# A change to a kernel

A Trainium2 kernel in Tile for eight cores. Each change is traced through the code before it is run; then its result is given, and at the end why.

## The inputs

From the reference program:

~~~python
kernel_name = 'mk_macaron_d1_jaxref_r8_9f22a4'
_drawn_inputs = setup_float32
def setup_float32(seed: int=0):
    np.random.seed(seed)
    _w = jnp.asarray
    def _L0_attn_setup():
        import jax, jax.numpy as jnp
        import numpy as np
        N_HEAD = 32
        ROPE_BASE = 10000.0
        def _rope_cos_sin(T, n_elem, dtype):
            theta = 1.0 / ROPE_BASE ** (jnp.arange(0, n_elem, 2, dtype=dtype) / n_elem)
            seq_idx = jnp.arange(T, dtype=dtype)
            idx_theta = jnp.outer(seq_idx, theta)
            idx_theta2 = jnp.concatenate([idx_theta, idx_theta], axis=-1)
            return (jnp.cos(idx_theta2), jnp.sin(idx_theta2))
        def _apply_rope(x, cos, sin):
            d2 = x.shape[-1] // 2
            rot = jnp.concatenate([-x[..., d2:], x[..., :d2]], axis=-1)
            return x * cos + rot * sin
        key = jax.random.key(0)
        k1, k2, k3, k4 = jax.random.split(key, 4)
        B, T, C = (1, 256, 512)
        s_in = 1.0 / np.sqrt(C)
        return {'x': jax.random.normal(k1, (B, T, C), jnp.float32), 'w_attn': jax.random.normal(k2, (3 * C, C), jnp.float32) * s_in, 'w_proj': jax.random.normal(k3, (C, C), jnp.float32) * s_in, 'adapter_wte': jax.random.normal(k4, (10, C), jnp.float32), 'gating': jnp.ones((1,), jnp.float32)}
    _L0_attn_in = _L0_attn_setup()
    def _L0_ffn_setup():
        import jax, jax.numpy as jnp
        import numpy as np
        HIDDEN = 512
        INTER = 1376
        def _ternary_quantize(w):
            scale = jnp.mean(jnp.abs(w))
            return jnp.clip(jnp.round(w / scale), -1.0, 1.0) * scale
        key = jax.random.key(0)
        kx, kg, ku, kd = jax.random.split(key, 4)
        x = jax.random.normal(kx, (2, 256, HIDDEN), dtype=jnp.float32)
        w_gate = _ternary_quantize(jax.random.normal(kg, (INTER, HIDDEN), dtype=jnp.float32) * 0.02)
        w_up = _ternary_quantize(jax.random.normal(ku, (INTER, HIDDEN), dtype=jnp.float32) * 0.02)
        w_down = _ternary_quantize(jax.random.normal(kd, (HIDDEN, INTER), dtype=jnp.float32) * 0.02)
        return {'x': x, 'w_gate': w_gate, 'w_up': w_up, 'w_down': w_down}
    _L0_ffn_in = _L0_ffn_setup()
    _d = {'L0_attn_x': _L0_attn_in['x'], 'L0_attn_w_attn': _L0_attn_in['w_attn'], 'L0_attn_w_proj': _L0_attn_in['w_proj'], 'L0_attn_adapter_wte': _L0_attn_in['adapter_wte'], 'L0_attn_gating': _L0_attn_in['gating'], 'L0_ffn_w_gate': _L0_ffn_in['w_gate'], 'L0_ffn_w_up': _L0_ffn_in['w_up'], 'L0_ffn_w_down': _L0_ffn_in['w_down']}
    _x0 = _d['L0_attn_x']
    _d['L0_attn_x'] = jax.random.normal(jax.random.fold_in(jax.random.key(0), 1), (4, 512, 512), dtype=_x0.dtype)
    del _x0
    return _d
def setup_float32(seed=0):
    import zlib
    import numpy as np
    out = dict(_drawn_inputs(seed))
    spreads = {}
    factors = {}
    for name, (base, spread) in spreads.items():
        noise = np.random.default_rng([zlib.crc32(name.encode()), seed]).standard_normal(out[name].shape)
        drawn = base * np.exp(spread * noise) if base else spread * noise
        out[name] = jnp.asarray(drawn.astype(out[name].dtype))
    for name, factor in factors.items():
        out[name] = (out[name] * factor).astype(out[name].dtype)
    return out
def setup_inputs():
    return {k: jnp.asarray(v).astype(jnp.bfloat16) for k, v in setup_float32(0).items()}
~~~

## The kernel

This version passes the check below. Lines that stand in the diff are not repeated here, as marked.

~~~python
import numpy as np
import ml_dtypes
import concourse.bass as bass
import concourse.tile as tile
from concourse import mybir
from concourse.libnrt import (
    PhysicalAddress,
    get_dma_mask_from_physical,
    logical_to_physical_core_id,
)
BF = mybir.dt.bfloat16
F32 = mybir.dt.float32
I8 = mybir.dt.int8
ALU = mybir.AluOpType
AF = mybir.ActivationFunctionType
AX = mybir.AxisListType
HF = 0.5 - 2.0**-17
I_TILES = [i * 128 for i in range(8)] + [992, 1120, 1248]
def input_shard_spec():
    return {"L0_attn_x": (("core_a", "core_b"), None, None)}
def _consts():
    ident = np.eye(128)
    r = np.arange(128)
    hr, jr = r // 32, r % 32
    rsum = (hr[:, None] == hr[None, :]) & (jr[:, None] % 16 == jr[None, :] % 16)
    dup = (hr[:, None] == hr[None, :]) & (jr[:, None] == jr[None, :] % 16)
    mav = (r[:, None] // 16) == (r[None, :] // 16)
    tri = r[None, :] >= r[:, None]
    sel = np.zeros((128, 128))
    for a in range(10):
        sel[a, a::16] = 1
    mak = np.zeros((128, 4, 16))
    for h in range(4):
        mak[32 * h : 32 * h + 32, h, 0:10] = 1
    ones = np.zeros((128, 2, 32))
    ones[:, 0, 0:16] = 1
    ones[:, 1, 16:32] = 1
    theta = 1.0 / 10000.0 ** (np.arange(0, 16, 2, dtype=np.float32) / np.float32(16))
    ang = np.outer(np.arange(512, dtype=np.float32), theta.astype(np.float32)).astype(np.float32)
    ang = np.concatenate([ang, ang], -1)
    cos, sin = np.cos(ang).T, np.sin(ang).T
    sgn = np.where(np.arange(16) < 8, -1.0, 1.0)[:, None]
    cs = np.tile(np.concatenate([cos, sin * sgn], 0), (4, 1))
    parts = [ident, rsum, dup, mav, tri, sel, mak.reshape(128, 64), ones.reshape(128, 64), cs]
    names = ["ident", "rsum", "dup", "mav", "tri", "sel", "mak", "ones", "cs"]
    offs, o = {}, 0
    for n, p in zip(names, parts):
        offs[n] = (o, o + p.shape[1])
        o += p.shape[1]
    return np.concatenate([p.astype(np.float32) for p in parts], 1).astype(ml_dtypes.bfloat16), offs
def kernel(tc, ins, outs):
    nc = tc.nc
    x, w_attn, w_proj = ins["L0_attn_x"], ins["L0_attn_w_attn"], ins["L0_attn_w_proj"]
    adapter, gating = ins["L0_attn_adapter_wte"], ins["L0_attn_gating"]
    w_gate, w_up, w_down = ins["L0_ffn_w_gate"], ins["L0_ffn_w_up"], ins["L0_ffn_w_down"]
    out = outs[0]
    cdata, coff = _consts()
    cdram = nc.inline_tensor(cdata, name="cdata")
    from contextlib import ExitStack
# ... lines 60 to 66 stand in the diff
        def T(shape, dt=BF, name=None):
            return P.tile(shape, dt, name=name)
        xn_in = [T([128, 2, 4, 128], name=f"xn_in{p}") for p in range(2)]
        y_in = [T([128, 2, 2, 128], name=f"y_in{p}") for p in range(2)]
        every = [T([128, 8, 512], name=f"every{p}") for p in range(2)]
        consts = T([128, cdata.shape[1]], name="consts")
        cid = coff["rsum"][0]
        def C(n, rows=128):
# ... lines 75 to 90 stand in the diff
        def load_gu(i0, i1):
            for w, t in ((w_gate, wgT), (w_up, wuT)):
                nc.sync.dma_start_transpose(out=t[:, :, i0:i1], in_=w[i0:i1, :])
        def load_d(a, n):
            i0 = I_TILES[a]
            nc.sync.dma_start_transpose(out=wdT[:, a : a + n, :], in_=w_down[:, i0 : i0 + n * 128])
        load_gu(0, 256)
        load_gu(256, 768)
        load_d(0, 4)
        load_gu(768, 1376)
# ... lines 101 to 131 stand in the diff
            rs = W.tile([128, 1], F32, name="rs")
            xn = W.tile([128, 512], BF, name="xn")
            nc.vector.bn_stats(out=st[:], in_=src)
# ... lines 135 to 149 stand in the diff
                    for k in range(4):
                        nc.tensor.matmul(
                            ps[:, a, w, :],
                            lhsT=wt[:, k, i0 : i0 + 128],
                            rhs=xnT(k),
                            start=k == 0,
# ... lines 156 to 201 stand in the diff
                        rhs=wdT[:, it, :],
# ... lines 203 to 220 stand in the diff
                shared_outs=[t[:] for t in (*xn_in, *y_in, *every)],
                sems=6,
            )
        )
        def me(arm):
            lg = arm.logical
            base = lg - lg % 8
            phys = lambda r: logical_to_physical_core_id(base + r, arm.node_id_4, trn_type="TRN2")
            return lg % 8, phys
        def masks(ps, pds):
            taken, res = 0, []
            per = 16 // len(pds)
            for pd in pds:
                free = get_dma_mask_from_physical(ps, pd) & ~taken
                mine = [e for e in range(16) if free >> e & 1][:per]
                assert len(mine) == per, (ps, pd, free)
                m = sum(1 << e for e in mine)
                taken |= m
                res.append(m)
            return res
        def transfer(src, dst, pd, mask, sem):
            pa = PhysicalAddress.from_phys(pd)
            return bass.RemoteDMATransfer(
                dma_engine_mask=mask,
                srcs=[src],
                dsts=[bass.Dst(dst, rid=pa.rid, pnc=pa.pnc, write_sem=sem)],
            )
        def pair_send(parts, sem, acquire):
            for arm in tc.SwitchCoreId([mybir.EngineType.Pool], n=128):
                rank, phys = me(arm)
                h = rank % 2
                ps = phys(rank)
                members = [rank - h, rank - h + 1]
                ms = masks(ps, [phys(m) for m in members])
                trs = []
                for dh, (m, mask) in enumerate(zip(members, ms)):
                    src, dst = parts(h, dh)
                    trs.append(transfer(src, dst, phys(m), mask, sem.sem))
# ... lines 259 to 357 stand in the diff
                for g in range(4):
                    nc.tensor.matmul(
                        ps[:, b, 4 * g : 4 * g + 4, :],
                        lhsT=qp[:, g, (2 * p + b) * 128 : (2 * p + b + 1) * 128],
                        rhs=akb[:, g],
                        start=True,
                        stop=True,
                    )
            s = ps[:].rearrange("p b h a -> p (b h) a")[:, :, 0:10]
            mx = W.tile([128, 32], F32, name="amx")
            e = W.tile([128, 32, 10], F32, name="aexp")
            nc.vector.tensor_reduce(out=mx[:], in_=s, axis=AX.X, op=ALU.max)
# ... lines 370 to 511 stand in the diff
                rank, phys = me(arm)
                if rank != 0:
                    ps, pd = phys(rank), phys(0)
                    cc.remote_dma_fused(
                        [transfer(fin[:, p, :], every[p][:, rank], pd, get_dma_mask_from_physical(ps, pd), cc.sems[4 + p].sem)]
                    )
                else:
                    n_eng = sum(bin(get_dma_mask_from_physical(phys(r), phys(0))).count("1") for r in range(1, 8))
                    cc.wait_inc(cc.sems[4 + p], n_eng, acquire=[every[p][:]])
            nc.sync.dma_start(out=out[0, 256 * p : 256 * p + 128, :], in_=fin[:, p, :])
# ... lines 522 to 540 stand in the diff
~~~

## The check

Each version is built for the chip and then run in the instruction-level simulator with its race detector on. The run must end, and the outputs must be finite and agree with the reference within bounds. A version can fail by a data race, a semaphore race, a deadlock, NaN or inf, wrong values, a read of memory that it has not written, or a refusal by the build. The simulator fills memory that was never written with NaN and refuses most reads of bytes that still belong to an earlier tile. Tile gives a tile its slot at its first write; tiles of one tag take their slots in the order in which the code first writes them, while other ready work may be reordered; a deadlock over slots is found when the kernel is built. The race detector takes semaphore waits and drains, with what follows from them, as order. Queue order serves between TensorE's matmuls and transposes, except in the row-tile case below; on another engine it does not order a compute instruction's write after an earlier compute instruction's read, whatever the distance. It also counts as data races, when nothing orders them, two engines on one PSUM bank and 32-partition quadrant, reads included; two matmuls from different row tiles of one tiling mode into one bank and quadrant; and two Pool instructions in which different Q7 cores both read or both write the same 16 partitions, the cores being counted from each operand's start partition. A wait on an engine's compute instruction covers its earlier compute instructions. Most reads of SBUF or PSUM bytes last written under another tensor's name are refused, padding included.

## Change 1, to the kernel above

~~~diff
--- before.py
+++ after.py
@@ -60,7 +60,18 @@
     with ExitStack() as es:
         P = es.enter_context(tc.sbuf_pool(name="persist", bufs=1))
         W = es.enter_context(tc.sbuf_pool(name="work", bufs=2))
-        W3 = es.enter_context(tc.sbuf_pool(name="work3", bufs=3))
+        PR = es.enter_context(tc.sbuf_pool(name="probs", bufs=12))
+        es.enter_context(
+            tc.manual_schedule(
+                engines={
+                    mybir.EngineType.PE,
+                    mybir.EngineType.Activation,
+                    mybir.EngineType.DVE,
+                    mybir.EngineType.Pool,
+                    mybir.EngineType.SP,
+                }
+            )
+        )
         pT = es.enter_context(tc.psum_pool(name="pT", bufs=2))
         pS = es.enter_context(tc.psum_pool(name="pS", bufs=2))
         pC = es.enter_context(tc.psum_pool(name="pC", bufs=2))
@@ -75,16 +86,19 @@
             a, b = coff[n]
             return consts[0:rows, a:b]
         ident = C("ident")
+        wrm = T([128, 512], name="wrm")
+        nc.vector.memset(wrm[:], 0.0)
+        neghalf = T([128, 1], F32, name="neghalf")
+        nc.vector.memset(neghalf[:], -0.5)
+        nhf = T([128, 1], F32, name="nhf")
+        nc.vector.memset(nhf[:], -HF)
+        dummy = T([1, 1], F32, name="dummy")
         ha = nc.scalar.partition_id() % 2
         xt = T([128, 2, 512], name="xt")
         for p in range(2):
             nc.scalar.dma_start(out=xt[:, p, :], in_=x[0, bass.ds(ha * 128 + p * 256, 128), :])
         nc.scalar.dma_start(out=consts[:, 0:cid], in_=cdram[:, 0:cid])
-        nc.scalar.dma_start(out=consts[:, cid:], in_=cdram[:, cid:])
-        ad = T([10, 512], name="ad")
-        nc.scalar.dma_start(out=ad[:], in_=adapter[:, :])
-        gt = T([128, 1], name="gt")
-        nc.scalar.dma_start(out=gt[:], in_=gating.rearrange("(a b) -> a b", a=1).broadcast_to([128, 1]))
+        nc.scalar.activation(out=dummy[:], in_=neghalf[0:1, :], func=AF.Silu)
         wgT = T([128, 4, 1376], name="wgT")
         wuT = T([128, 4, 1376], name="wuT")
         wdT = T([128, 11, 512], name="wdT")
@@ -101,31 +115,19 @@
         load_d(4, 4)
         load_d(8, 3)
         hs = nc.sync.partition_id() % 2
-        waT = T([128, 3, 4, 256], name="waT")
-        for w in range(3):
-            nc.sync.dma_start_transpose(
-                out=waT[:, w, :, :], in_=w_attn[bass.ds(hs * 256 + w * 512, 256), :]
-            )
-        wpT = T([128, 4, 512], name="wpT")
-        last_tr = nc.sync.dma_start_transpose(out=wpT[:], in_=w_proj[:, :])
-        nc.gpsimd.memset(wdT[0:32, 8, :], 0.0)
-        neghalf = T([128, 1], F32, name="neghalf")
-        nc.vector.memset(neghalf[:], -0.5)
-        dummy = T([1, 1], F32, name="dummy")
-        nc.scalar.activation(out=dummy[:], in_=neghalf[0:1, :], func=AF.Silu)
-        cnt = [0]
-        def evac(o, i, eng=None, scale=None):
-            cnt[0] += 1
-            e = eng or ("v" if cnt[0] % 3 else "s")
-            if e == "v":
-                if scale is None:
-                    nc.vector.tensor_copy(out=o, in_=i)
-                else:
-                    nc.vector.tensor_scalar(o, i, scale, None, op0=ALU.mult)
-            elif scale is None:
-                nc.scalar.copy(out=o, in_=i)
-            else:
-                nc.scalar.mul(out=o, in_=i, mul=scale)
+        wa = T([128, 3, 2, 512], name="wa")
+        for w in (1, 2, 0):
+            nc.sync.dma_start(
+                out=wa[:, w],
+                in_=w_attn[bass.ds(hs * 256 + w * 512, 256), :].rearrange("(b p) c -> p b c", p=128),
+            )
+        wp = T([128, 4, 512], name="wp")
+        nc.sync.dma_start(out=wp[:], in_=w_proj.rearrange("(b p) c -> p b c", p=128))
+        nc.sync.dma_start(out=consts[:, cid:], in_=cdram[:, cid:])
+        ad = T([10, 512], name="ad")
+        nc.sync.dma_start(out=ad[:], in_=adapter[:, :])
+        gt = T([128, 1], name="gt")
+        nc.sync.dma_start(out=gt[:], in_=gating.rearrange("(a b) -> a b", a=1).broadcast_to([128, 1]))
         def layernorm_T(src, dst):
             st = W.tile([128, 6], F32, name="st")
             mv = W.tile([128, 2], F32, name="mv")
@@ -135,15 +137,21 @@
             nc.vector.bn_aggr(out=mv[:], in_=st[:])
             nc.vector.tensor_scalar(rs[:], mv[:, 1:2], 1e-5, None, op0=ALU.add)
             nc.gpsimd.tensor_tensor(out=rs[:], in0=rs[:], in1=neghalf[:], op=ALU.pow)
-            nc.vector.tensor_scalar(
-                xn[:], src, mv[:, 0:1], rs[:], op0=ALU.subtract, op1=ALU.mult
-            )
+            yield
+            nc.vector.tensor_scalar(xn[:], src, mv[:, 0:1], rs[:], op0=ALU.subtract, op1=ALU.mult)
             ps = pT.tile([128, 4, 128], BF, name="ptx", tag="pT")
             for k in range(4):
                 nc.tensor.transpose(ps[:, k, :], xn[:, k * 128 : k * 128 + 128], ident)
-            evac(dst, ps[:], "v")
-        def ffn_mm(pool, tag, its, xnT, nt):
-            ps = pool.tile([128, len(its), 2, nt], F32, name="gu", tag=tag)
+            yield
+            nc.vector.tensor_copy(out=dst, in_=ps[:])
+        def run(*gens):
+            gens = list(gens)
+            while gens:
+                for g in list(gens):
+                    if next(g, StopIteration) is StopIteration:
+                        gens.remove(g)
+        def ffn_mm(its, xnT, nt):
+            ps = pS.tile([128, len(its), 2, nt], F32, name="gu", tag="pS")
             for a, it in enumerate(its):
                 i0 = I_TILES[it]
                 for w, wt in enumerate((wgT, wuT)):
@@ -156,46 +164,49 @@
                             stop=k == 3,
                         )
             return ps
-        def ffn_act(ps, its, nt, iq, tanh, pool_clip):
+        def ffn_act(ps, its, nt):
             q = len(its)
             shp = [128, q, nt]
             nm = f"{q * nt}"
             s = W.tile(shp, F32, name="silu", tag="silu" + nm)
             v = W.tile(shp, F32, name="vv", tag="vv" + nm)
-            g, u = ps[:, :, 0, :], ps[:, :, 1, :]
-            if tanh:
-                nc.scalar.activation(out=s[:], in_=g, func=AF.Tanh, scale=1.0 / 256)
-                nc.vector.scalar_tensor_tensor(out=s[:], in0=s[:], scalar=1.0, in1=g, op0=ALU.add, op1=ALU.mult)
-                nc.vector.scalar_tensor_tensor(
-                    out=v[:], in0=s[:], scalar=0.5 / 128, in1=u, op0=ALU.mult, op1=ALU.mult
-                )
-            else:
-                nc.scalar.activation(out=s[:], in_=g, func=AF.Silu, scale=1.0 / 128)
-                nc.vector.tensor_tensor(out=v[:], in0=s[:], in1=u, op=ALU.mult)
             c = W.tile(shp, F32, name="clip", tag="clip" + nm)
             w8 = W.tile(shp, I8, name="w8", tag="w8" + nm)
-            ce = nc.gpsimd if pool_clip else nc.vector
-            ce.tensor_scalar(c[:], v[:], -HF, HF, op0=ALU.max, op1=ALU.min)
-            nc.vector.tensor_tensor(out=w8[:], in0=v[:], in1=c[:], op=ALU.subtract)
-            nc.scalar.mul(out=iq[:, its[0] : its[0] + q, :], in_=w8[:], mul=128.0)
-            return s
-        def ffn_out(ps, resid, dst):
-            c = W.tile([128, 512], F32, name="clip2", tag="clip2")
-            w8 = W.tile([128, 512], I8, name="w82", tag="w82")
-            nc.vector.tensor_scalar(c[:], ps, -HF, HF, op0=ALU.max, op1=ALU.min)
-            nc.vector.tensor_tensor(out=w8[:], in0=ps, in1=c[:], op=ALU.subtract)
+            g, u = ps[:, :, 0, :], ps[:, :, 1, :]
+            nc.scalar.activation(out=s[:], in_=g, func=AF.Silu, scale=1.0 / 128)
+            nc.vector.tensor_tensor(out=v[:], in0=s[:], in1=u, op=ALU.mult)
+            nc.vector.tensor_scalar(c[:], v[:], -HF, 0.0, op0=ALU.add, op1=ALU.max)
+            nc.vector.scalar_tensor_tensor(out=w8[:], in0=v[:], scalar=HF, in1=c[:], op0=ALU.add, op1=ALU.min)
+            return w8
+        def ffn_conv(w8, its, iq):
+            nc.scalar.mul(out=iq[:, its[0] : its[0] + len(its), :], in_=w8[:], mul=128.0)
+        def ffn_out(ps, resid, dst, n=512):
+            c = W.tile([128, n], F32, name="clip2", tag=f"clip2{n}")
+            w8 = W.tile([128, n], I8, name="w82", tag=f"w82{n}")
+            nc.scalar.activation(out=c[:], in_=ps, func=AF.Relu, bias=nhf[:], scale=1.0)
+            nc.vector.scalar_tensor_tensor(out=w8[:], in0=ps, scalar=HF, in1=c[:], op0=ALU.add, op1=ALU.min)
             nc.vector.scalar_tensor_tensor(out=dst, in0=w8[:], scalar=0.5, in1=resid, op0=ALU.mult, op1=ALU.add)
         IT_PAIRS = [[0, 1], [2, 3], [4, 5], [6, 7], [8, 9], [10]]
-        IT_QUADS = [[0, 1, 2, 3], [4, 5, 6, 7], [8, 9, 10]]
+        IT_QUADS = [[0, 1, 2, 3], [4, 5, 6, 7], [8, 9], [10]]
+        warm = pS.tile([128, 512], F32, name="warm", tag="pS")
+        for i in range(12):
+            nc.tensor.matmul(warm[:], lhsT=wrm[:, 0:128], rhs=wrm[:], start=True, stop=True)
         xnT1 = T([128, 4, 2, 128], name="xnT1")
+        run(*[layernorm_T(xt[:, p, :], xnT1[:, :, p, :]) for p in range(2)])
+        nc.gpsimd.memset(every[0][:].bitcast(F32), 0.0)
+        nc.gpsimd.memset(every[1][:].bitcast(F32), 0.0)
+        vz = T([128, 4, 16, 32], name="vz")
+        nc.gpsimd.memset(vz[:].bitcast(F32), 0.0)
+        pa = [T([128, 32, 16], name=f"pa{p}") for p in range(2)]
         for p in range(2):
-            layernorm_T(xt[:, p, :], xnT1[:, :, p, :])
+            nc.gpsimd.memset(pa[p][:].bitcast(F32), 0.0)
+        nc.gpsimd.memset(wdT[0:32, 8, :], 0.0)
         iq1 = T([128, 11, 256], name="iq1")
         x1 = T([128, 2, 512], F32, name="x1")
         acc = [pC.tile([128, 512], F32, name=f"down{t}", tag="pC") for t in range(2)]
         def down1(its):
-            for it in its:
-                for t in range(2):
+            for t in range(2):
+                for it in its:
                     nc.tensor.matmul(
                         acc[t][:],
                         lhsT=iq1[:, it, t * 128 : t * 128 + 128],
@@ -203,18 +214,17 @@
                         start=it == 0,
                         stop=it == 10,
                     )
+        w8s = []
         for i, its in enumerate(IT_PAIRS):
-            ps = ffn_mm(pS, "pS", its, lambda k: xnT1[:, k, :, :], 256)
+            ps = ffn_mm(its, lambda k: xnT1[:, k, :, :], 256)
+            w8s.append(ffn_act(ps, its, 256))
+            if i >= 1:
+                ffn_conv(w8s[i - 1], IT_PAIRS[i - 1], iq1)
             if i >= 2:
                 down1(IT_PAIRS[i - 2])
-            s_last = ffn_act(ps, its, 256, iq1, False, False)
-        nc.scalar.activation(out=dummy[:], in_=s_last[0:1, 0, 0:1], func=AF.Exp)
+        ffn_conv(w8s[5], IT_PAIRS[5], iq1)
         down1(IT_PAIRS[4])
         down1(IT_PAIRS[5])
-        for t in range(2):
-            ffn_out(acc[t][:], xt[:, t, :], x1[:, t, :])
-        for t in every:
-            nc.gpsimd.memset(t[:].bitcast(F32), 0.0)
         cc = es.enter_context(
             tc.collective(
                 replica_groups=[list(range(8))],
@@ -259,99 +269,130 @@
                 cc.remote_dma_fused(trs)
             cc.wait_inc(sem, 16, acquire=[acquire])
         xnT2 = [T([128, 4, 128], name=f"xnT2{p}") for p in range(2)]
-        for p in range(2):
-            layernorm_T(x1[:, p, :], xnT2[p][:])
+        def ln2(p):
+            ffn_out(acc[p][:], xt[:, p, :], x1[:, p, :])
+            yield from layernorm_T(x1[:, p, :], xnT2[p][:])
             pair_send(lambda h, dh: (xnT2[p][:], xn_in[p][:, h]), cc.sems[p], xn_in[p][:])
+            yield
+        run(ln2(0), ln2(1))
+        nc.scalar.activation(out=dummy[:], in_=neghalf[0:1, :], func=AF.Exp)
         wqkT = T([128, 4, 2, 4, 4, 32], name="wqkT")
-        for w in range(2):
-            dst = wqkT[:, :, w].rearrange("p k g h d -> p k (g h) d")
-            sv = waT[:, w].rearrange("p k (h d) -> p k h d", d=16)
-            e = nc.vector.tensor_copy if w == 0 else nc.gpsimd.tensor_copy
-            for k in range(4):
-                e(out=dst[:, k, :, 0:16], in_=sv[:, k])
-                e(out=dst[:, k, :, 16:24], in_=sv[:, k, :, 8:16])
-                e(out=dst[:, k, :, 24:32], in_=sv[:, k, :, 0:8])
-        wvT = waT[:, 2]
+        wvT = T([128, 4, 256], name="wvT")
+        wpT = T([128, 4, 512], name="wpT")
+        def wa_T(w, cp):
+            ps = pS.tile([128, 2, 4, 128], BF, name="ptw", tag="pS")
+            for b in range(2):
+                for k in range(4):
+                    nc.tensor.transpose(ps[:, b, k, :], wa[:, w, b, k * 128 : k * 128 + 128], ident)
+            for b in range(2):
+                if w == 2:
+                    cp(out=wvT[:, :, b * 128 : b * 128 + 128], in_=ps[:, b])
+                    continue
+                dst = wqkT[:, :, w, 2 * b : 2 * b + 2].rearrange("p k g h d -> p k (g h) d")
+                sv = ps[:, b].rearrange("p k (h d) -> p k h d", d=16)
+                cp(out=dst[:, :, :, 0:16], in_=sv)
+                cp(out=dst[:, :, :, 16:24], in_=sv[:, :, :, 8:16])
+                cp(out=dst[:, :, :, 24:32], in_=sv[:, :, :, 0:8])
+        wa_T(1, nc.scalar.copy)
+        wa_T(0, nc.vector.tensor_copy)
+        wa_T(2, nc.scalar.copy)
+        def wp_T():
+            for o in range(2):
+                ps = pT.tile([128, 4, 2, 128], BF, name="ptwp", tag="pT")
+                for b in range(2):
+                    for k in range(4):
+                        nc.tensor.transpose(ps[:, k, b, :], wp[:, 2 * o + b, k * 128 : k * 128 + 128], ident)
+                nc.vector.tensor_copy(
+                    out=wpT[:, :, o * 256 : o * 256 + 256], in_=ps[:].rearrange("p k b o -> p k (b o)")
+                )
+                yield
         adT = T([128, 4, 10], name="adT")
-        ps = pT.tile([128, 4, 16], BF, name="ptad", tag="pT")
-        for kc in range(4):
-            nc.tensor.transpose(ps[:, kc, 0:10], ad[:, kc * 128 : kc * 128 + 128], ident[0:10, 0:10])
-        evac(adT[:], ps[:, :, 0:10], "v")
         ak2 = T([128, 4, 10], name="ak2")
-        psk = pT.tile([128, 4, 10], F32, name="psk", tag="pT")
-        for g in range(4):
+        akb = T([128, 4, 4, 16], name="akb")
+        av = T([10, 256], name="av")
+        avb = T([128, 2, 128], name="avb")
+        def adapter_kv():
+            ps = pT.tile([128, 4, 16], BF, name="ptad", tag="pT")
             for kc in range(4):
-                nc.tensor.matmul(
-                    psk[:, g, :],
-                    lhsT=wqkT[:, kc, 1, g].rearrange("p h d -> p (h d)"),
-                    rhs=adT[:, kc, :],
-                    start=kc == 0,
-                    stop=kc == 3,
+                nc.tensor.transpose(ps[:, kc, 0:10], ad[:, kc * 128 : kc * 128 + 128], ident[0:10, 0:10])
+            nc.vector.tensor_copy(out=adT[:], in_=ps[:, :, 0:10])
+            yield
+            psk = pT.tile([128, 4, 10], F32, name="psk", tag="pT")
+            for g in range(4):
+                for kc in range(4):
+                    nc.tensor.matmul(
+                        psk[:, g, :],
+                        lhsT=wqkT[:, kc, 1, g].rearrange("p h d -> p (h d)"),
+                        rhs=adT[:, kc, :],
+                        start=kc == 0,
+                        stop=kc == 3,
+                    )
+            nc.vector.tensor_copy(out=ak2[:], in_=psk[:])
+            yield
+            psv = pT.tile([128, 256], F32, name="psv", tag="pT")
+            for kc in range(4):
+                nc.tensor.matmul(psv[0:10], lhsT=adT[:, kc, :], rhs=wvT[:, kc], start=kc == 0, stop=kc == 3)
+            nc.vector.tensor_copy(out=av[:], in_=psv[0:10])
+            yield
+            psk2 = pT.tile([128, 4, 10], F32, name="psk2", tag="pT")
+            nc.tensor.matmul(psk2[:], lhsT=C("dup"), rhs=ak2[:], start=True, stop=True)
+            nc.vector.memset(akb[:], 0.0)
+            for g in range(4):
+                nc.vector.tensor_tensor(
+                    out=akb[:, g, :, 0:10],
+                    in0=psk2[:, g, :].unsqueeze(1).broadcast_to([128, 4, 10]),
+                    in1=C("mak").rearrange("p (h a) -> p h a", h=4)[:, :, 0:10],
+                    op=ALU.mult,
                 )
-        evac(ak2[:], psk[:], "v")
-        psk2 = pT.tile([128, 4, 10], F32, name="psk2", tag="pT")
-        nc.tensor.matmul(psk2[:], lhsT=C("dup"), rhs=ak2[:], start=True, stop=True)
-        akb = T([128, 4, 4, 16], name="akb")
-        for g in range(4):
-            nc.vector.memset(akb[:, g], 0.0)
+            yield
+            psv2 = pT.tile([128, 2, 128], F32, name="psv2", tag="pT")
+            nc.tensor.matmul(psv2[:], lhsT=C("sel", 10), rhs=av[:], start=True, stop=True)
             nc.vector.tensor_tensor(
-                out=akb[:, g, :, 0:10],
-                in0=psk2[:, g, :].unsqueeze(1).broadcast_to([128, 4, 10]),
-                in1=C("mak").rearrange("p (h a) -> p h a", h=4)[:, :, 0:10],
-                op=ALU.mult,
-            )
-        psv = pT.tile([128, 256], F32, name="psv", tag="pT")
-        for kc in range(4):
-            nc.tensor.matmul(psv[0:10], lhsT=adT[:, kc, :], rhs=wvT[:, kc], start=kc == 0, stop=kc == 3)
-        av = T([10, 256], name="av")
-        evac(av[:], psv[0:10], "v")
-        psv2 = pT.tile([128, 2, 128], F32, name="psv2", tag="pT")
-        nc.tensor.matmul(psv2[:], lhsT=C("sel", 10), rhs=av[:], start=True, stop=True)
-        avb = T([128, 2, 128], name="avb")
-        nc.vector.tensor_tensor(
-            out=avb[:], in0=psv2[:], in1=C("mav").unsqueeze(1).broadcast_to([128, 2, 128]), op=ALU.mult
-        )
+                out=avb[:], in0=psv2[:], in1=C("mav").unsqueeze(1).broadcast_to([128, 2, 128]), op=ALU.mult
+            )
+            yield
         qp = T([128, 4, 512], name="qp")
         kd = T([128, 4, 512], name="kd")
-        vz = T([128, 4, 16, 32], name="vz")
-        nc.gpsimd.memset(vz[:], 0.0)
-        pa = T([128, 32, 16], name="pa")
-        nc.gpsimd.memset(pa[:], 0.0)
         ones = C("ones").rearrange("p (a b) -> p a b", a=2)
-        def qkv(p):
+        tri = C("tri")
+        yT = [T([128, 2, 2, 128], name=f"yT{p}") for p in range(2)]
+        paT = [T([128, 2, 256], name=f"paT{p}") for p in range(2)]
+        def vproj(p):
             xi = xn_in[p]
-            tok = slice(p * 256, p * 256 + 256)
             for b in range(2):
                 ps = pT.tile([128, 8, 2, 16], F32, name="psv_", tag="pT")
                 for kc in range(4):
-                    nc.tensor.matmul(
-                        ps[:], lhsT=xi[:, b, kc, :], rhs=wvT[:, kc], start=kc == 0, stop=kc == 3
-                    )
-                kb = 2 * p + b
-                dst = vz[:, kb].rearrange("p (a b) d -> p a b d", b=2)
+                    nc.tensor.matmul(ps[:], lhsT=xi[:, b, kc, :], rhs=wvT[:, kc], start=kc == 0, stop=kc == 3)
+                dst = vz[:, 2 * p + b].rearrange("p (a b) d -> p a b d", b=2)
                 for eo in range(2):
-                    evac(dst[:, :, eo, eo * 16 : eo * 16 + 16], ps[:, :, eo, :], "v")
+                    nc.vector.tensor_copy(out=dst[:, :, eo, eo * 16 : eo * 16 + 16], in_=ps[:, :, eo, :])
+                yield
+        def qk(p, gg):
+            xi = xn_in[p]
+            tok = slice(p * 256, p * 256 + 256)
             cs2 = C("cs")[:, tok].unsqueeze(1).broadcast_to([128, 2, 256])
-            for gg in range(0, 4, 2):
-                for w in (1, 0):
-                    ps = pT.tile([128, 2, 256], F32, name="psqk", tag="pT")
-                    for g in range(2):
-                        for kc in range(4):
-                            nc.tensor.matmul(
-                                ps[:, g, :],
-                                lhsT=wqkT[:, kc, w, gg + g].rearrange("p h d -> p (h d)"),
-                                rhs=xi[:, :, kc, :],
-                                start=kc == 0,
-                                stop=kc == 3,
-                            )
-                    if w == 0:
-                        nc.vector.tensor_tensor(out=qp[:, gg : gg + 2, tok], in0=ps[:], in1=cs2, op=ALU.mult)
-                    else:
-                        kr = W.tile([128, 2, 256], BF, name="kr")
-                        nc.vector.tensor_tensor(out=kr[:], in0=ps[:], in1=cs2, op=ALU.mult)
-                        ps2 = pT.tile([128, 2, 256], F32, name="pskd", tag="pT")
-                        nc.tensor.matmul(ps2[:], lhsT=C("rsum"), rhs=kr[:], start=True, stop=True)
-                        nc.scalar.copy(out=kd[:, gg : gg + 2, tok], in_=ps2[:])
+            kr = None
+            for w in (1, 0):
+                ps = pT.tile([128, 2, 256], F32, name="psqk", tag="pT")
+                for g in range(2):
+                    for kc in range(4):
+                        nc.tensor.matmul(
+                            ps[:, g, :],
+                            lhsT=wqkT[:, kc, w, gg + g].rearrange("p h d -> p (h d)"),
+                            rhs=xi[:, :, kc, :],
+                            start=kc == 0,
+                            stop=kc == 3,
+                        )
+                if w == 0:
+                    nc.vector.tensor_tensor(out=qp[:, gg : gg + 2, tok], in0=ps[:], in1=cs2, op=ALU.mult)
+                else:
+                    kr = W.tile([128, 2, 256], BF, name="kr")
+                    nc.vector.tensor_tensor(out=kr[:], in0=ps[:], in1=cs2, op=ALU.mult)
+                yield
+            ps2 = pT.tile([128, 2, 256], F32, name="pskd", tag="pT")
+            nc.tensor.matmul(ps2[:], lhsT=C("rsum"), rhs=kr[:], start=True, stop=True)
+            nc.scalar.copy(out=kd[:, gg : gg + 2, tok], in_=ps2[:])
+            yield
         def adapter_attn(p):
             ps = pT.tile([128, 2, 16, 16], F32, name="psas", tag="pT")
             for b in range(2):
@@ -370,142 +411,135 @@
             nc.vector.tensor_tensor(
                 out=e[:], in0=s, in1=mx[:].unsqueeze(2).broadcast_to([128, 32, 10]), op=ALU.subtract
             )
+            yield
             nc.scalar.activation(out=e[:], in_=e[:], func=AF.Exp, scale=512.0**-0.5)
             sm = W.tile([128, 32], F32, name="asum")
+            yield
             nc.vector.tensor_reduce(out=sm[:], in_=e[:], axis=AX.X, op=ALU.add)
             nc.vector.reciprocal(out=sm[:], in_=sm[:])
             nc.vector.tensor_scalar(sm[:], sm[:], gt[:], None, op0=ALU.mult)
             nc.vector.tensor_tensor(
-                out=pa[:, :, 0:10], in0=e[:], in1=sm[:].unsqueeze(2).broadcast_to([128, 32, 10]), op=ALU.mult
-            )
+                out=pa[p][:, :, 0:10], in0=e[:], in1=sm[:].unsqueeze(2).broadcast_to([128, 32, 10]), op=ALU.mult
+            )
+            yield
             pst = pT.tile([128, 2, 2, 128], BF, name="ptpa", tag="pT")
             for b in range(2):
                 for c in range(2):
                     nc.tensor.transpose(
                         pst[:, c, b, :],
-                        pa[:, b * 16 + c * 8 : b * 16 + c * 8 + 8, :].rearrange("p h a -> p (h a)"),
+                        pa[p][:, b * 16 + c * 8 : b * 16 + c * 8 + 8, :].rearrange("p h a -> p (h a)"),
                         ident,
                     )
-            paT = W.tile([128, 2, 256], BF, name="paT")
-            evac(paT[:], pst[:].rearrange("p c b q -> p c (b q)"), "v")
-            return paT
-        tri = C("tri")
-        def nosync(after, before):
-            tc.add_manual_dep(
-                after.ins,
-                before.ins.name,
-                mybir.DependencyInfo(mybir.DependencyClass.NoSync, mybir.DependencyReason.DATA),
-                reason="accumulation start",
-            )
-        def attention(p, yT):
-            q0 = 256 * p
+            nc.vector.tensor_copy(out=paT[p][:], in_=pst[:].rearrange("p c b q -> p c (b q)"))
+            yield
+        def scores(p, c, m, un):
+            g, hp = 2 * c + m // 2, m % 2
+            tot = un[-1][3] + un[-1][2]
+            ps = pS.tile([128, 2, 512], F32, name="sc", tag="pS")
+            for kb, qs, n, off in un:
+                for hi in range(2):
+                    j = 2 * hp + hi
+                    rows = slice(32 * j, 32 * j + 32)
+                    nc.tensor.matmul(
+                        ps[:, hi, off : off + n],
+                        lhsT=kd[rows, g, kb * 128 : kb * 128 + 128],
+                        rhs=qp[rows, g, 256 * p + qs : 256 * p + qs + n],
+                        start=True,
+                        stop=True,
+                        tile_position=(32 * j, 0),
+                    )
+            pr = PR.tile([128, 2, 512], BF, name="pr")
+            nc.scalar.activation(out=pr[:, :, 0:tot], in_=ps[:, :, 0:tot], func=AF.Exp, scale=0.25)
+            for kb, qs, n, off in un:
+                if kb >= 2 * p:
+                    nc.vector.tensor_tensor(
+                        out=pr[:, :, off : off + 128],
+                        in0=pr[:, :, off : off + 128],
+                        in1=tri.unsqueeze(1).broadcast_to([128, 2, 128]),
+                        op=ALU.mult,
+                    )
+            return pr
+        def pv(p, c, un, prs, nz):
             nkb = 2 * p + 2
-            shapes = (
-                [[(0, 0, 256, 0), (1, 128, 128, 256)]]
-                if p == 0
-                else [[(0, 0, 256, 0), (1, 0, 256, 256)], [(2, 0, 256, 0), (3, 128, 128, 256)]]
-            )
-            state = {}
-            def scores(c, gi, hp, un):
-                g = 2 * c + gi
-                tot = un[-1][3] + un[-1][2]
-                ps = pS.tile([128, 2, 512], F32, name="sc", tag="pS")
-                for kb, qs, n, off in un:
-                    for hi in range(2):
-                        j = 2 * hp + hi
-                        rows = slice(32 * j, 32 * j + 32)
-                        nc.tensor.matmul(
-                            ps[:, hi, off : off + n],
-                            lhsT=kd[rows, g, kb * 128 : kb * 128 + 128],
-                            rhs=qp[rows, g, q0 + qs : q0 + qs + n],
-                            start=True,
-                            stop=True,
-                            tile_position=(32 * j, 0),
-                        )
-                pr = W3.tile([128, 2, 512], BF, name="pr")
-                nc.scalar.activation(out=pr[:, :, 0:tot], in_=ps[:, :, 0:tot], func=AF.Exp, scale=0.25)
-                for kb, qs, n, off in un:
-                    if kb >= 2 * p:
-                        nc.vector.tensor_tensor(
-                            out=pr[:, :, off : off + 128],
-                            in0=pr[:, :, off : off + 128],
-                            in1=tri.unsqueeze(1).broadcast_to([128, 2, 128]),
-                            op=ALU.mult,
-                        )
-                return pr
-            def pv(c, gi, hp, un, pr):
-                if gi == 0 and hp == 0 and un[0][0] == 0:
-                    state["nz"] = pC.tile([128, 2, 256], F32, name="nz", tag="pC")
-                nz = state["nz"]
-                m = 2 * gi + hp
-                rows = slice(32 * m, 32 * m + 32)
-                for kb, qs, n, off in un:
-                    for hi in range(2):
-                        h = 8 * c + 2 * m + hi
-                        for z in range(2):
-                            mm = nc.tensor.matmul(
-                                nz[rows, z, qs : qs + n],
-                                lhsT=ones[:, hi, :] if z else vz[:, kb, h, :],
-                                rhs=pr[:, hi, off : off + n],
+            for kb, qs, n, off in un:
+                for hi in range(2):
+                    for z in range(2):
+                        for m in range(4):
+                            nc.tensor.matmul(
+                                nz[32 * m : 32 * m + 32, z, qs : qs + n],
+                                lhsT=ones[:, hi, :] if z else vz[:, kb, 8 * c + 2 * m + hi, :],
+                                rhs=prs[m][:, hi, off : off + n],
                                 start=kb == 0 and hi == 0 and z == 0,
                                 stop=kb == nkb - 1 and hi == 1,
                                 tile_position=(0, 32 * m),
                                 skip_group_check=True,
                             )
-                            if kb == 0 and hi == 0 and z == 0:
-                                state["first"] = mm
-                            else:
-                                nosync(mm, state["first"])
-            def norm(c):
-                if c == 0:
-                    state["paT"] = adapter_attn(p)
-                nz = state["nz"]
-                ya = pT.tile([128, 256], F32, name="ya", tag="pT")
-                nc.tensor.matmul(ya[:], lhsT=avb[:, c, :], rhs=state["paT"][:, c, :], start=True, stop=True)
-                rz = W.tile([128, 256], F32, name="rz")
-                nc.vector.reciprocal(out=rz[:], in_=nz[:, 1, :])
-                nc.vector.tensor_tensor(out=rz[:], in0=nz[:, 0, :], in1=rz[:], op=ALU.mult)
-                nc.vector.tensor_tensor(
-                    out=yT[:, :, c, :],
-                    in0=rz[:].rearrange("p (b q) -> p b q", b=2),
-                    in1=ya[:].rearrange("p (b q) -> p b q", b=2),
-                    op=ALU.add,
-                )
-            todo = [(c, gi, hp, un) for c in range(2) for gi in range(2) for hp in range(2) for un in shapes]
-            pend = []
+        def norm(p, c, nz):
+            ya = pT.tile([128, 256], F32, name="ya", tag="pT")
+            nc.tensor.matmul(ya[:], lhsT=avb[:, c, :], rhs=paT[p][:, c, :], start=True, stop=True)
+            rz = W.tile([128, 256], F32, name="rz")
+            nc.vector.reciprocal(out=rz[:], in_=nz[:, 1, :])
+            nc.vector.tensor_tensor(out=rz[:], in0=nz[:, 0, :], in1=rz[:], op=ALU.mult)
+            nc.vector.tensor_tensor(
+                out=yT[p][:, :, c, :],
+                in0=rz[:].rearrange("p (b q) -> p b q", b=2),
+                in1=ya[:].rearrange("p (b q) -> p b q", b=2),
+                op=ALU.add,
+            )
+        SHAPES = [
+            [[(0, 0, 256, 0), (1, 128, 128, 256)]],
+            [[(0, 0, 256, 0), (1, 0, 256, 256)], [(2, 0, 256, 0), (3, 128, 128, 256)]],
+        ]
+        batches = [(p, c, un) for p in range(2) for c in range(2) for un in SHAPES[p]]
+        def attention(fill):
+            late, nzs = None, {}
             def flush():
-                u, pr = pend.pop(0)
-                pv(*u, pr)
-                if u[1] == 1 and u[2] == 1 and u[3] is shapes[-1]:
-                    norm(u[0])
-            for u in todo:
-                pr = scores(*u)
-                pend.append((u, pr))
-                if len(pend) > 1:
-                    flush()
+                b, (p, c, un), prs = late
+                if un is SHAPES[p][0]:
+                    nzs[p, c] = pC.tile([128, 2, 256], F32, name="nz", tag="pC")
+                pv(p, c, un, prs, nzs[p, c])
+                if un is SHAPES[p][-1]:
+                    norm(p, c, nzs[p, c])
+                    if c == 1:
+                        send_y(p)
+            for b, (p, c, un) in enumerate(batches):
+                prs = []
+                for m in range(4):
+                    prs.append(scores(p, c, m, un))
+                    fill(b, m)
+                    if m == 1 and late:
+                        flush()
+                late = b, (p, c, un), prs
             flush()
-            return pr
+        def send_y(p):
+            pair_send(lambda h, dh: (yT[p][:, dh], y_in[p][:, h]), cc.sems[2 + p], y_in[p][:])
         x2 = T([128, 2, 512], F32, name="x2")
         fin = T([128, 2, 512], name="fin")
+        xnT3 = [T([128, 4, 128], name=f"xnT3{p}") for p in range(2)]
         def proj_ln(p):
-            pj = pC.tile([128, 512], F32, name="pj", tag="pC")
+            pj = pT.tile([128, 512], F32, name="pj", tag="pT")
             for kc in range(4):
                 nc.tensor.matmul(
                     pj[:], lhsT=y_in[p][:, kc // 2, kc % 2, :], rhs=wpT[:, kc, :], start=kc == 0, stop=kc == 3
                 )
             nc.vector.tensor_tensor(out=x2[:, p, :], in0=pj[:], in1=x1[:, p, :], op=ALU.add)
-            xnT3 = W.tile([128, 4, 128], BF, name="xnT3")
-            layernorm_T(x2[:, p, :], xnT3[:])
-            return xnT3
-        def ffn2(p, xnT3):
+            yield from layernorm_T(x2[:, p, :], xnT3[p][:])
+        def ffn2(p):
             iq2 = W.tile([128, 11, 128], BF, name="iq2")
-            groups = IT_PAIRS if p == 0 else IT_QUADS
-            for its in groups:
-                ps = ffn_mm(pT if p == 0 else pS, "pT" if p == 0 else "pS", its, lambda k: xnT3[:, k, :], 128)
-                ffn_act(ps, its, 128, iq2, p == 0, p == 0)
             ac = pC.tile([128, 512], F32, name="dn2", tag="pC")
-            for it in range(11):
-                nc.tensor.matmul(ac[:], lhsT=iq2[:, it, :], rhs=wdT[:, it, :], start=it == 0, stop=it == 10)
+            def down(its):
+                for it in its:
+                    nc.tensor.matmul(ac[:], lhsT=iq2[:, it, :], rhs=wdT[:, it, :], start=it == 0, stop=it == 10)
+            prev = None
+            for its in IT_QUADS:
+                ps = ffn_mm(its, lambda k: xnT3[p][:, k, :], 128)
+                w8 = ffn_act(ps, its, 128)
+                ffn_conv(w8, its, iq2)
+                if prev:
+                    down(prev)
+                prev = its
+                yield
+            down(prev)
             ffn_out(ac[:], x2[:, p, :], fin[:, p, :])
         def gather(p):
             for arm in tc.SwitchCoreId([mybir.EngineType.Pool], n=128):
@@ -522,19 +556,26 @@
             for r in range(1, 8):
                 t0 = 256 * p + (r % 2) * 128
                 nc.sync.dma_start(out=out[r // 2, t0 : t0 + 128, :], in_=every[p][:, r, :])
-        yT = [T([128, 2, 2, 128], name=f"yT{p}") for p in range(2)]
-        def send_y(p):
-            pair_send(lambda h, dh: (yT[p][:, dh], y_in[p][:, h]), cc.sems[2 + p], y_in[p][:])
-        qkv(0)
-        attention(0, yT[0])
-        qkv(1)
-        send_y(0)
-        last = attention(1, yT[1])
-        xnT3 = proj_ln(0)
-        ffn2(0, xnT3)
-        nc.scalar.activation(out=dummy[:], in_=last[0:1, 0, 0:1], func=AF.Silu)
-        send_y(1)
+        def chain(*gs):
+            for g in gs:
+                yield from g
+        run(adapter_kv())
+        run(qk(0, 0))
+        run(vproj(0))
+        first = chain(qk(0, 2), adapter_attn(0), qk(1, 0), vproj(1), qk(1, 2), wp_T(), adapter_attn(1))
+        nfill = [0]
+        def fill(b, m):
+            n = 2 if b < 2 else 1
+            if b >= 5 and m == 0:
+                run(proj_ln(0))
+            for _ in range(n):
+                next(first, None)
+        attention(fill)
+        for _ in first:
+            pass
+        nc.scalar.activation(out=dummy[:], in_=neghalf[0:1, :], func=AF.Silu)
+        run(ffn2(0))
+        run(proj_ln(1))
         gather(0)
-        xnT3 = proj_ln(1)
-        ffn2(1, xnT3)
+        run(ffn2(1))
         gather(1)
~~~

### Trace

1. Hunks in order.
- Pools: `W3` goes; `PR` (bufs=12) and `tc.manual_schedule` over PE, Activation, DVE, Pool and SP arrive.
- Constants: `wrm`, `neghalf`, `nhf`, `dummy` are early. `consts[:, cid:]`, `ad` and `gt` move to SP.
- Weights: `wa` and `wp` are loaded plainly and transposed later on PE.
- `layernorm_T` is a generator. The clip in `ffn_act`/`ffn_out` is rewritten, and `ffn_conv` is split off.
- Warm matmuls use `pS`. The Pool memsets of `every`, `vz` and `pa` move up.
- FFN 1 is pipelined by one conversion and two down steps. `ln2` is interleaved.
- `wa_T` (pS), `wp_T` (pT) and `adapter_kv` (pT) are added.
- qkv becomes `vproj` and `qk`. `adapter_attn` has four yields and `pa`/`paT` per p. Attention runs in batches with fillers; `pj` moves to pT, `ffn2` to pS.
- The tail is a new order of projections, FFN 2 and gathers.

2. Space. PSUM: the largest pT tile (`psqk`, `psas`, `ptwp`, `pj`) is 2048 bytes, one bank, 2 slots. The largest pS tile (`gu`, `sc`) is 4096 bytes, 2 banks, 2 slots. pC has 2 of one bank. 2+4+2 = 8 banks, which is all. SBUF: persist is about 129,600 bytes (FFN weights 33,280; `every` 16,384; `wqkT` 8,192; `wa`+`wp` 10,240 are the largest). W is about 21,700 × 2 and PR is 2048 × 12 = 24,576. The sum is about 197,600 bytes. The Trainium skill's SBUF page leaves about 208 KiB, so the margin exceeds 5 KiB.

3. Clip arithmetic. New: `c = max(v-HF, 0)`, `w8 = min(v+HF, c)`. v=3 gives c=3-HF and min(3+HF, 3-HF)=3-HF. v=0.2 gives c=0 and min(0.2+HF, 0)=0. v=-3 gives -3+HF. The old `v - clip(v)` gives the same three values. In `ffn_out`, `Relu(ps + nhf)` with `nhf=-HF` is the same c; the bias is a [128,1] fp32 operand. ACT and DVE both read the bank of `acc`, but DVE needs `c` from ACT, so they are ordered. The old tanh path equals silu(g/128)*u, so its removal is neutral.

4. LayerNorm generators. `run` makes round trips: both first parts, then both `ptx` tiles, then both copies. Two live pT tiles meet two slots; `st`, `mv`, `rs`, `xn` have two slots each. In `ln2`, Pool gets pow 0, pow 1, send 0, wait 0, send 1, wait 1. Could a pair of cores block each other? Each core's send precedes its own wait, and send 0 depends on nothing behind wait 0. No cycle.

5. FFN 1. Trip 0: gu0, act0. Trip 1: gu1, act1, conv0. Trip 2: gu2 takes gu0's slot (act0 has read it), act2 takes `w8` slot 0 (conv0 precedes), conv1, `down1([0,1])` reads iq1 0 and 1. Trip 5: gu5, act5 (tag 256), conv4, down1 pair 3. Then conv5, pair 4, pair 5. Each acc starts at it=0 and stops at 10, in separate banks. `warm` has no reader, and the tile after next in its slot is another PE write in queue order. The memset of `wdT[0:32, 8, :]` still stands after `load_d(8, 3)` and before down1 of pair 4.

6. Weight transposes. `wa[p,w,b,c]` is row b*128+p. Its transpose puts c on partitions at `ps[:, b, k, row]`. Head 8b+h' lands at g=2b+h'//4, which the slice `2 * b : 2 * b + 2` with `(g h)` gives. Parts 0:16, 8:16 and 0:8 repeat the old copies. `wp` row (2o+b)*128+r lands at column o*256+b*128+r, as the DMA transpose placed it. Outputs are bf16 with unit step and even runs, which the skill's PSUM page allows. Each `ptw` is 2048 bytes in one bank, and all transposes precede its copies.

7. Adapter. `adT` uses ad and ident; `ak2` needs wqkT w=1, `av` needs wvT, both written by then. `akb` is cleared whole before the four products. `psas` takes all 16 columns from akb. `pa[p]` columns 10:16 come from the early Pool memset. Each pT tile is consumed before its yield.

8. Filler schedule. Is everything written before it is read? Steps of `first`: qk(0,2) 1-3, adapter_attn(0) 4-7, qk(1,0) 8-10, vproj(1) 11-12, qk(1,2) 13-15, wp_T 16-17, adapter_attn(1) 18-21. Fills: b=0 gives 1-8, b=1 9-16, b=2 17-20, b=3 starts at 21.
- b=0 reads g 0,1 from qk(0,0).
- b=1 reads g 2,3, finished at step 3. Its flush at m=1 needs paT[0] from step 7.
- b=2 reads p=1 g 0,1, finished at step 10.
- b=3's flush reads vz kb 0,1; b=4's reads vz kb 2,3 (step 12) and norm(1,0) needs paT[1] (step 21).
- b=4 reads g 2,3, finished at step 15.
- proj_ln(0) runs once, at b=5, m=0. `y_in[0]` was acquired by send_y(0) at b=2, m=1, and wpT ended at step 17.
All close.

9. PR slots. The late batch holds 4 and the current one at most 4, so 8 of 12. pC, after the two `acc` tiles: nz(0,0), nz(0,1), nz(1,0), nz(1,1), dn2, dn2; each third tile of these follows the norm that read the first. At most one nz is being filled.

10. `pv` without `nosync`. Does a z=1 matmul find its bits cleared? The bank holds z=0 and z=1. For each quadrant m the z=0 matmul with kb=0, hi=0 starts; the loop issues z=0 for all m, then z=1, then hi=1. The PSUM page says a start clears the bank on the written quadrants and a matmul without it overwrites where the bit is clear. PE is in `manual_schedule`, whose code order replaces the removed edges; the page on TensorE states program-order completion of matmuls. For p=1, un 1 starts nothing and adds.

11. Row tiles. In `scores` j=2hp+hi writes bank hi of the pS tile: one row tile per bank and tile. A later tile in that slot waits on the Exp that read it. No two row tiles meet in one bank and quadrant unordered.

12. Remaining generators. `kr` lives over one other step of qk, W has two slots. `proj_ln(0)` holds pT tiles when `first` is exhausted, so nothing is suspended with a pT tile. ffn2 frees each gu by its act before two more are written; the last group is 10, stop=True.

13. Cores. Pool order: xn sends and waits, y 0, pow for proj 0, y 1, pow for proj 1, gather 0, gather 1. Rank 0 waits in gather(0) only for fins that other ranks produce without rank 0's later work. Semaphores 0-5 each keep one use and count. Sources `xnT2`, `yT`, `fin` are never rewritten. `every` is cleared before the collective opens, so no remote write can precede it. The waT and wpT crossbar transposes are gone, and wdT's are consumed before the first send, so that core's own transposes end before it sends.

14. Weighing. No fault found. One code order satisfies every data and slot dependency, so in-order engines cannot cycle. The riskiest new access is the filler-fed read of `paT`, `kd` and `wpT`, closed by the count in step 8; next is the start-flag order of `pv`, closed in step 10. The residue is builder behaviour of `manual_schedule` around the core switches. The forecast is a pass.

Verdict before the run: it passes the check (chance of passing: 84 in 100).

### Result

The version passed the check.

## Why change 1 passed

A near version read memory that it had not written, or went out of bounds:

~~~text
concourse.bass_interp.WorkerFailure: Worker process crashed during simulation: 1 (exit code 1), 2 (exit code 1), 3 (exit code 1), 4 (exit code 1), 5 (exit code 1), 6 (exit code 1), 7 (exit code 1), 8 (exit code 1)
Worker 1 raised RuntimeError: Attempt to read data for sbuf tensor paT0_746 (id: 89) accessed memory that's uninitialized
(The other workers' errors are in this exception's `raised`, and on stderr.)
~~~

From that version to this one:

~~~diff
--- before.py
+++ after.py
@@ -566,5 +566,5 @@
         nfill = [0]
         def fill(b, m):
-            n = 1 if b else 1
+            n = 2 if b < 2 else 1
             if b >= 5 and m == 0:
                 run(proj_ln(0))
~~~

The weak point is the hand-placed filler order. `manual_schedule` covers PE, Activation, DVE, Pool and SP, and `fill` decides how many steps of `first` are written between score tiles. `qk(0, 2)` takes steps 1 to 3 and `adapter_attn(0)` takes 4 to 7. Only step 7 writes `paT[0]`, through `nc.vector.tensor_copy(out=paT[p][:], ...)`. Its first reader is `norm(0, 0)`, called by the flush in batch 1 after m=1.

With `n = 2 if b < 2 else 1`, batch 0 runs steps 1 to 8, and 12 steps are written when that flush comes. With the near version's `n = 1 if b else 1`, batch 0 runs steps 1 to 4 and batch 1 runs 5 and 6 before the flush. The `ya` matmul is then written one step before the `paT[0]` copy. That agrees with the message, which names `paT0_746` as uninitialized. The message does not name the instruction, but the `ya` matmul in `norm` is the only reader of `paT[0]` in the printed code.

By the same count, the near version would also start batch 2 with 8 steps written, while its first scores read the p=1 `qp` of group 0, which step 9 writes (the message shows only the first fault). Batch 2 takes key blocks 0 and 1, whose `kd` comes from p=0; the p=1 `kd` of step 10 is first read in batch 3. The deciding rule comes from the code's call order and the check's rule on unwritten memory: a read written ahead of its producer has nothing to wait for.

On a chip. No chip run of this version is shown, and a pass in the simulator leaves that open.

The trace in hindsight. The forecast was right. Step 8 decided it: its 21 steps, the 8 written in batch 0 and step 7 for `paT[0]` all recount correctly.

Step 4 is false in "send 0, wait 0, send 1, wait 1": `cc.wait_inc` executes nothing by default and holds no engine; later accesses of the acquired buffer wait. Step 13 repeats this in "xn sends and waits" and "Rank 0 waits in gather(0)". Step 9 is false in "so 8 of 12": the flush after m=1 consumes the late four, so at most 4+2 = 6 tiles are live.

Steps 10 and 14 leaned on unprinted behaviour of `manual_schedule`; the pass settles that doubt for this program in the simulator only.

To carry over. Where a change feeds generator steps between other work under a manual schedule, number the steps and check at each flush that the step writing each buffer has already been issued. Count from the exact call position inside the batch.
